# A change to a kernel

A Trainium2 kernel in raw Bass. Each change is traced through the code before it is run; then its result is given, and at the end why.

## The inputs

From the reference program:

~~~python
kernel_name = 'mk_audio_tower_d1_tok_audfeat256_r4_088b6a'
~~~

The reference program's inputs, by name, type and shape:

~~~text
x: float32 [16, 4, 375]
L0_tok_conv_w: float32 [9, 4, 4, 3]
L0_tok_conv_b: float32 [9, 4]
L0_tok_bn_gamma: float32 [9, 4]
L0_tok_bn_beta: float32 [9, 4]
L0_tok_bn_mean: float32 [9, 4]
L0_tok_bn_var: float32 [9, 4]
L0_tok_out_w: float32 [64, 4, 1]
L0_tok_out_b: float32 [64]
L0_attn_ln_gamma: float32 [64]
L0_attn_ln_beta: float32 [64]
L0_attn_W_qkv: float32 [768, 64]
L0_attn_W_gate: float32 [256, 64]
L0_attn_b_gate: float32 [256]
L0_attn_W_final: float32 [64, 256]
L0_attn_b_final: float32 [64]
L0_ffn_weight: float32 [1, 8, 64, 64]
L0_ffn_proj_w: float32 [8, 64]
L0_ffn_proj_b: float32 [8]
L0_ffn_scale: float32 [1, 1, 64]
~~~

## The kernel

This version passes the check below. Parts that the changes do not touch are left out, as marked.

~~~python
from contextlib import ExitStack
import concourse.bass as bass
from concourse import mybir
F32 = mybir.dt.float32
F16 = mybir.dt.float16
ALU = mybir.AluOpType
ACT = mybir.ActivationFunctionType
AX = mybir.AxisListType
B, CH, N = 16, 4, 375
BLOCKS, TAPS = 9, 3
C = 64
HEADS, D = 8, 32
INNER = HEADS * D
TP, TT = 125, 3
TPAD = TP + 1
HG = 2
E, PATTERNS = 8, 256
PAIRS = C // 2
LOOKS = PAIRS // 2
EPS = 1e-5
SCALE = float(D) ** -0.5
BASE = 256.0
ROUND = 1.5 * 2.0 ** 23
BC = B * CH
CUT = 188
GROUPS = HG * TT
NEG = -1
PLAN = [
    [["tokT", "R3", "look0"], ["q0", "k0", "sum"]],
    [["q1", "k1"], ["final", "look1", "look2"]],
    [["gate0", "look3"], ["gate1", "look4", "v01"]],
    [["v2", "look5", "R0", "look6"], ["sgnT", "look7", "look8"]],
    [["look9", "R1", "look10"], ["logit", "look11", "look12"]],
    [["one0", "look13", "R2"], ["one1", "look14", "look15"]],
]
STAGE = {"tokT": "P", "q0": "P", "q1": "P", "k0": "P", "k1": "P", "gate0": "P", "gate1": "P",
         "v01": "P", "v2": "P", "final": "F", "sgnT": "F", "logit": "F", "one0": "F", "one1": "F",
         "R0": "X", "R1": "X", "R2": "X", "R3": "Y", "sum": "Y"}
STAGE.update({f"look{i}": "X" for i in range(LOOKS)})
FREED_BY_ACT = {"gate0", "gate1", "sgnT", "one0", "one1", "v01", "v2"}
def uses_of(stages):
    return [n for g in PLAN for h in g for n in h if STAGE[n] in stages and n[0] != "R"]
class Ring:
    def __init__(self, stages, used, by_act, by_dve, even, before):
        self.names, self.used, self.by_act, self.by_dve, self.even = uses_of(stages), used, by_act, by_dve, even
        self.before = before
    def bank(self, name):
        return (self.names.index(name) + self.even) % 2
    def filled(self, name):
        return self.used + self.names.index(name) + 1
    def freed(self, name):
        i = self.names.index(name)
        act = name in FREED_BY_ACT
        n = sum((x in FREED_BY_ACT) == act for x in self.names[:i + 1])
        return (self.by_act if act else self.by_dve) + n
    def previous(self, name):
        i = self.names.index(name)
# ... lines 58 to 69 left out
        later = self.before[self.before.index(p) + 1:]
        n = sum((x in FREED_BY_ACT) == act for x in later)
        return act, (self.by_act if act else self.by_dve) - n
def build(nc, x, conv_w, conv_p, out_w, ln_g, ln_b, w_in, gate_b, w_fin, fin_b, experts, proj_w, proj_b,
          scale, c_ident, c_sel, c_sum, c_pat, c_score, c_bias, out):
    with ExitStack() as ctx:
        def sb(name, shape, dt=F32):
            return ctx.enter_context(nc.sbuf_tensor(name, shape, dt))
        def psum(name, shape, dt=F32):
            return ctx.enter_context(nc.psum_tensor(name, shape, dt))
        def sem(name):
            return ctx.enter_context(nc.semaphore(name))
        scores = psum("scores", [128, 2, 2, 512])
        attend = psum("attend", [128, 512])
        packed = psum("packed", [128, 512])
        work = psum("work", [128, 2, 512])
# ... lines 86 to 116 left out
        H = sb("H", [TP, B, TT, C])
# ... lines 118 to 121 left out
        table = sb("table", [128, 2, PAIRS * C], F16)
# ... lines 123 to 127 left out
        stack = [sb(f"stack{i}", [128, 2, 4, HG, N], F16) for i in range(2)]
        vv = [sb(f"vv{i}", [TP, TT, INNER]) for i in range(2)]
        gate = [sb(f"gate{i}", [128, HG, N]) for i in range(2)]
        mx = sb("mx", [TP, 2, 4])
        probs = sb("probs", [TP, 2, 4, N])
        rs = sb("rs", [TP, 2, 4])
        ri = sb("ri", [TP, 2, 4])
        vn = sb("vn", [TP, 2, 4, D])
        att = sb("att", [128, HG, N])
        x3 = [sb(f"x3_{i}", [TP, TT, C]) for i in range(2)]
        c3 = sb("c3", [TP, TT, C])
        q3 = sb("q3", [TP, TT, C])
        z3 = sb("z3", [TP, TT, C])
        st3 = sb("st3", [TP, 4, TT])
        zsg = sb("zsg", [TP, 2, TT, 2, C], F16)
        zxT = [sb(f"zxT{i}", [128, 2, N], F16) for i in range(2)]
        bits = sb("bits", [E, N], F16)
        onehot = [sb(f"onehot{i}", [128, 2, N], F16) for i in range(2)]
        prod = sb("prod", [128, 8, N], F16)
        pk = sb("pk", [128, N])
        dig = sb("dig", [TP, TT, PAIRS])
        yy = sb("yy", [TP, TT, PAIRS, 2])
        yo = sb("yo", [TP, TT, C])
        ld_conv, ld_x, ld_ow, ld_ex, ld_w, ld_c = (sem(n) for n in ("ld_conv", "ld_x", "ld_ow", "ld_ex", "ld_w", "ld_c"))
        consts_set = sem("consts_set")
        ones_set = sem("ones_set")
        bn_ready = sem("bn_ready")
        conv_done = sem("conv_done")
        relu_lo, relu_hi = sem("relu_lo"), sem("relu_hi")
        shifted = sem("shifted")
# ... lines 158 to 164 left out
        work_full, work_act, work_dve = sem("work_full"), sem("work_act"), sem("work_dve")
        zn_ready, pool_link, dve_link = sem("zn_ready"), sem("pool_link"), sem("dve_link")
        high_ready, stacked = sem("high_ready"), sem("stacked")
        scored, max_ready, exp_done = sem("scored"), sem("max_ready"), sem("exp_done")
        sum_inverse, v_ready, av_done, gated = sem("sum_inverse"), sem("v_ready"), sem("av_done"), sem("gated")
# ... lines 170 to 176 left out
        STEPS = B + 3
        LOOP0, LOOP1 = 4, 14
        def stages(s):
            on = {"P": 0 <= s + 1 < B, "F": 0 <= s - 1 < B, "X": 0 <= s - 2 < B, "Y": 0 <= s - 3 < B}
            return "".join(k for k in on if on[k])
# ... lines 182 to 184 left out
        def run_steps(eng, step):
            used = by_act = by_dve = 0
            before = []
            s = -1
            while s < STEPS:
                st = stages(s)
                names = uses_of(st)
                if s == LOOP0:
                    turns = (LOOP1 - LOOP0) // 2
                    with eng.Fori(0, turns) as j:
                        for k in range(2):
                            ring = Ring(st, j * (2 * len(full)) + (used + k * len(full)),
                                        j * (2 * per_act) + (by_act + k * per_act),
                                        j * (2 * per_dve) + (by_dve + k * per_dve),
                                        (used + k * len(full)) % 2, before[-2:] if k == 0 else names[-2:])
                            step(j * 2 + (s + k), (s + k) % 2, st + "A", ring)
                    used, by_act, by_dve = (used + 2 * turns * len(full), by_act + 2 * turns * per_act,
                                            by_dve + 2 * turns * per_dve)
                    s = LOOP1
                else:
                    step(s, s % 2, st + ("A" if 0 <= s < B else ""),
                         Ring(st, used, by_act, by_dve, used % 2, before[-2:]))
                    used += len(names)
                    by_act += sum(n in FREED_BY_ACT for n in names)
                    by_dve += sum(n not in FREED_BY_ACT for n in names)
                    s += 1
                before = before + names
        def transposed_tiles(bank):
            return work[:, bank, :].bitcast(F16)[:, 0:2 * TT * TPAD].rearrange("p (i n) -> p i n", n=TPAD)[:, :, 0:TP]
        def geq(eng, semaphore, count):
            if not isinstance(count, int) or count > 0:
                eng.wait_ge(semaphore, count)
        @block.sync
        def _(sp):
            sp.dma_start(xa[0][0:BC, :], x).then_inc(ld_x, 16)
            sp.dma_start(cw[:], conv_w).then_inc(ld_conv, 16)
            sp.dma_start(cp[:], conv_p).then_inc(ld_conv, 16)
            sp.dma_start(pat[:], c_pat).then_inc(ld_ex, 16)
            sp.dma_start(ex[:], experts).then_inc(ld_ex, 16)
            sp.dma_start(ow[:], out_w).then_inc(ld_ow, 16)
            for r in range(2):
                sp.dma_start(w32[C * r:C * r + C, :], w_in).then_inc(ld_w, 16)
                sp.dma_start(pw32[C * r:C * r + C, :], proj_w).then_inc(ld_w, 16)
            sp.dma_start(wf[:], w_fin).then_inc(ld_w, 16)
            sp.dma_start(gb[:], gate_b).then_inc(ld_w, 16)
            for dst, src in ((ident, c_ident), (sel, c_sel), (sums, c_sum), (score, c_score), (sbias, c_bias),
                             (pb, proj_b)):
                sp.dma_start(dst[:], src).then_inc(ld_c, 16)
            for dst, src in ((lng, ln_g), (lnb, ln_b), (finb, fin_b), (scl, scale)):
                sp.dma_start(dst[:], src.partition_broadcast(TP)).then_inc(ld_c, 16)
            def step(s, par, st, ring):
                if "Y" in st:
                    dst = out[s - 3:s - 2] if isinstance(s, int) else out[bass.ds(sp.snap(s - 3), 1)]
                    sp.wait_ge(y_ready, s - 3 + 1)
                    sp.dma_start(dst.rearrange("o (p t) c -> (o p) t c", t=TT), yo[:]).then_inc(stored, 16)
                if "P" in st:
                    b = s + 1
                    sp.wait_ge(work_dve, ring.freed("k1"))
                    geq(sp, stacked, 256 * b)
                    for r in range(4):
                        qi, ki = r // 2, 2 + r % 2
                        for h in range(4):
                            sp.dma_start(stack[1 - par][D * r:D * r + D, :, h, :, :],
                                         qk[D * h:D * h + D, qi:ki + 1:ki - qi, :, :]).then_inc(stacked, 16)
            run_steps(sp, step)
            sp.wait_ge(stored, 16 * B)
        @block.tensor
        def _(pe):
            def table_mm(i):
                bank = (attend, packed)[i % 2]
                if i == 0:
                    pe.wait_ge(ld_ex, 32)
                if i >= 2:
                    pe.wait_ge(sg_ready, i - 1)
                hp, dg, ch = i // 8, i // 4 % 2, i % 4
                pe.matmul(bank[:], pat[:, 128 * hp:128 * hp + 128], ex[:, dg, 512 * ch:512 * ch + 512],
                          start=True, stop=True).then_inc(tab_done, 1)
            pe.wait_ge(ld_conv, 32)
            pe.wait_ge(ld_x, 16)
            for n in range(BLOCKS):
# ... lines 265 to 269 left out
                for t in range(TAPS):
                    for c in range(2):
# ... lines 272 to 275 left out
                        mm = pe.matmul(scores[BC * c:BC * c + BC, n % 2, 0, lo - cuts[c][0]:hi - cuts[c][0]],
                                       cw[:, n * TAPS + k, :], cur[0:BC, lo - sh:hi - sh],
                                       start=(t == 0), stop=(t == len(spans[c]) - 1), skip_group_check=True)
                mm.then_inc(conv_done, 1)
                table_mm(n)
            pe.wait_ge(x_ready, BLOCKS)
            pe.wait_ge(ones_set, 2)
            pe.wait_ge(ld_ow, 16)
            for i in range(2 * TT):
# ... lines 285 to 287 left out
                pe.matmul(scores[0:TP, i % 4 // 2, i % 2, :], xa[BLOCKS % 2][:, t:N:TT], ow[:, 512 * bh:512 * bh + 512],
                          start=True, stop=True).then_inc(h_done, 1)
            for i in range(BLOCKS, 16):
                table_mm(i)
# ... lines 292 to 296 left out
            def step(s, par, st, ring):
                nxt = 1 - par
                def open_bank(name):
                    prev = ring.previous(name)
                    if prev:
                        pe.wait_ge(work_act if prev[0] else work_dve, prev[1])
                    return work[:, ring.bank(name), :]
                def tokT():
                    pe.wait_ge(zn_ready, s + 2)
                    o = open_bank("tokT").bitcast(F16)
                    for i in range(2):
                        for t in range(TT):
                            mm = pe.transpose(o[:, TPAD * (TT * i + t):TPAD * (TT * i + t) + TP],
                                              zsp[nxt][:, i, t, :, :].rearrange("p a c -> p (a c)"), ident[0:TP, 0:TP])
                    mm.then_inc(work_full, 1)
                def feature_major(name, col, src):
                    if name == "q0":
                        pe.wait_ge(work_dve, ring.freed("tokT"))
                    o = open_bank(name)
                    pe.matmul(o[:, 0:N], wh[:, col:col + 128], znT[:, src, :], start=True, stop=False)
                    pe.matmul(o[:, 0:N], wl[:, col:col + 128], znT[:, src, :], start=False, stop=True).then_inc(work_full, 1)
                def token_major(name, tiles):
                    o = open_bank(name)
                    for j, t in enumerate(tiles):
                        for w in (wh, wl):
                            mm = pe.matmul(o[0:TP, INNER * j:INNER * j + INNER], znT[:, 1, TP * t:TP * t + TP],
                                           w[:, 2 * INNER:3 * INNER], start=(w is wh), stop=(w is wl))
                    mm.then_inc(work_full, 1)
                def final():
                    pe.wait_ge(gated, 2 * (s - 1) + 2)
                    o = open_bank("final")
                    for t in range(TT):
                        for g in range(HG):
                            mm = pe.matmul(o[0:TP, C * t:C * t + C], att[:, g, TP * t:TP * t + TP], wfh[:, g, :],
                                           start=(g == 0), stop=(g == HG - 1))
                    mm.then_inc(work_full, 1)
                def sgnT():
                    pe.wait_ge(split_ready, s)
                    pe.wait_ge(sign_ready, s)
                    o = open_bank("sgnT").bitcast(F16)
                    for i in range(2):
                        for t in range(TT):
                            mm = pe.transpose(o[:, TPAD * (TT * i + t):TPAD * (TT * i + t) + TP],
                                              zsg[:, i, t, :, :].rearrange("p a c -> p (a c)"), ident[0:TP, 0:TP])
                    mm.then_inc(work_full, 1)
                def logit():
                    pe.wait_ge(work_act, ring.freed("sgnT"))
                    o = open_bank("logit")
                    pe.matmul(o[0:E, 0:N], pwh[:], zxT[nxt][:, 0, :], start=True, stop=False)
                    pe.matmul(o[0:E, 0:N], pwl[:], zxT[nxt][:, 0, :], start=False, stop=True).then_inc(work_full, 1)
                def one(i):
                    if i == 0:
                        pe.wait_ge(work_dve, ring.freed("logit"))
                    o = open_bank(f"one{i}")
                    pe.matmul(o[:, 0:N], score[:, 128 * i:128 * i + 128], bits[:], start=True,
                              stop=True).then_inc(work_full, 1)
                def look(r):
                    o = open_bank(f"look{r}")
                    pe.matmul(o[:, 0:N], table[:, 0, 128 * r:128 * r + 128], onehot[par][:, 0, :], start=True, stop=False)
                    pe.matmul(o[:, 0:N], table[:, 1, 128 * r:128 * r + 128], onehot[par][:, 1, :], start=False,
                              stop=True).then_inc(work_full, 1)
                def reduce(q, b):
                    if q == 0:
                        geq(pe, pk_copied, b)
                    if q < 3:
                        pe.wait_ge(work_dve, ring.freed(f"look{4 * q + 3}"))
                    for c in range(4):
                        r = 4 * q + c
                        mm = pe.matmul(packed[32 * c:32 * c + 32, 0:N], sel[:, r, :], prod[:, r % 8, :],
                                       start=(q == 0), stop=(q == 3), skip_group_check=True)
                    mm.then_inc(reduced, 1)
                def total():
                    pe.wait_ge(pk_copied, s - 2)
                    o = open_bank("sum")
                    for t in range(TT):
                        mm = pe.matmul(o[0:TP, PAIRS * t:PAIRS * t + PAIRS], pk[:, TP * t:TP * t + TP], sums[:],
                                       start=True, stop=True)
                    mm.then_inc(work_full, 1)
                def last_reduce():
                    pe.wait_ge(work_dve, ring.by_dve)
                    reduce(3, s - 3)
                def sum_queries(b, g, slot):
                    pe.wait_ge(v_ready, 6 * b + g + 1)
                    if g % TT == 0:
                        geq(pe, gated, 2 * b + g // TT)
                    for h in range(4):
                        mm = pe.matmul(attend[32 * h:32 * h + 32, 0:N], vn[:, slot, h, :], probs[:, slot, h, :],
                                       start=(g % TT == 0), stop=(g % TT == TT - 1), skip_group_check=True)
                    mm.then_inc(av_done, 1)
                todo = {"tokT": tokT, "q0": lambda: feature_major("q0", 0, 1), "q1": lambda: feature_major("q1", 128, 1),
                        "k0": lambda: feature_major("k0", INNER, 1), "k1": lambda: feature_major("k1", INNER + 128, 1),
                        "gate0": lambda: feature_major("gate0", 3 * INNER, 0),
                        "gate1": lambda: feature_major("gate1", 3 * INNER + 128, 0),
                        "v01": lambda: token_major("v01", (0, 1)), "v2": lambda: token_major("v2", (2,)),
                        "final": final, "sgnT": sgnT, "logit": logit, "one0": lambda: one(0), "one1": lambda: one(1),
                        "R0": lambda: reduce(0, s - 2), "R1": lambda: reduce(1, s - 2), "R2": lambda: reduce(2, s - 2),
                        "R3": last_reduce, "sum": total}
                for r in range(LOOKS):
                    todo[f"look{r}"] = lambda r=r: look(r)
                if "A" in st:
                    pe.wait_ge(stacked, 256 * (s + 1))
                for g in range(GROUPS):
                    hg, t = g // TT, g % TT
                    for p in range(2):
                        if "A" in st:
                            geq(pe, exp_done, 24 * s + 4 * (g - 1) + 2 * p + 2)
                            for h in range(2):
                                mm = pe.matmul(scores[0:TP, p, h, 0:N], stack[par][:, 0, 2 * p + h, hg, TP * t:TP * t + TP],
                                               stack[par][:, 1, 2 * p + h, hg, :], start=True, stop=True)
                            mm.then_inc(scored, 1)
                        for name in PLAN[g][p]:
                            if STAGE[name] in st:
                                todo[name]()
                        if p == 1:
                            if g == 0 and "F" in st:
                                sum_queries(s - 1, 5, 1)
                            if g > 0 and "A" in st:
                                sum_queries(s, g - 1, (g - 1) % 2)
            run_steps(pe, step)
        @block.scalar
        def _(act):
            def table_sign(i):
                act.wait_ge(tab_done, i + 1)
                hp, dg, ch = i // 8, i // 4 % 2, i % 4
                act.activation(sg[:, hp, dg, 512 * ch:512 * ch + 512], (attend, packed)[i % 2][:],
                               ACT.Sign).then_inc(sg_ready, 1)
            act.wait_ge(ld_conv, 32)
            for n in range(BLOCKS):
                act.wait_ge(conv_done, n + 1)
                act.activation(hr[:, CUT:N], scores[BC:2 * BC, n % 2, 0, 0:N - CUT], ACT.Relu,
                               bias=cp[BC:2 * BC, 0, n:n + 1]).then_inc(relu_hi, 1)
                table_sign(n)
            for i in range(1, 2 * TT, 2):
# ... lines 430 to 440 left out
            def step(s, par, st, ring):
                nxt = 1 - par
                def high(i):
                    name = ("q0", "q1", "k0", "k1")[i]
                    if name == "q0":
                        geq(act, stacked, 256 * (s + 1))
                    act.wait_ge(work_full, ring.filled(name))
                    act.activation(qk[:, 2 * (i // 2), i % 2, :], work[:, ring.bank(name), 0:N], ACT.Copy,
                                   scale=(-SCALE if i < 2 else 1.0)).then_inc(high_ready, 1)
                def gates(i):
                    name = f"gate{i}"
                    if i == 0:
                        geq(act, gated, 2 * s)
                    act.wait_ge(work_full, ring.filled(name))
                    act.activation(gate[nxt][:, i, :], work[:, ring.bank(name), 0:N], ACT.Tanh, bias=gbh[:, i:i + 1],
                                   scale=0.5).then_inc(work_act, 1)
                def values(name, t, n):
                    if name == "v01":
                        geq(act, v_ready, 6 * s)
                    act.wait_ge(work_full, ring.filled(name))
                    act.activation(vv[nxt][:, t:t + n, :].rearrange("p t c -> p (t c)"),
                                   work[0:TP, ring.bank(name), 0:INNER * n], ACT.Copy).then_inc(work_act, 1)
                def sign():
                    act.wait_ge(cen_ready, s)
                    for r in range(2):
                        a = act.activation(zsg[:, 1, :, r, :], c3[:], ACT.Sign)
                    a.then_inc(sign_ready, 1)
                def transposed():
                    act.wait_ge(work_full, ring.filled("sgnT"))
                    act.activation(zxT[nxt][:].rearrange("p a (t n) -> p (a t) n", t=TT),
                                   transposed_tiles(ring.bank("sgnT")), ACT.Copy).then_inc(work_act, 1)
                def one(i):
                    name = f"one{i}"
                    act.wait_ge(work_full, ring.filled(name))
                    act.activation(onehot[nxt][:, i, :], work[:, ring.bank(name), 0:N], ACT.Relu,
                                   bias=sbias[:, i:i + 1]).then_inc(work_act, 1)
                def copy_packed():
                    act.wait_ge(reduced, 4 * (s - 3) + 4)
                    act.activation(pk[:], packed[:, 0:N], ACT.Copy).then_inc(pk_copied, 1)
                todo = {"q0": lambda: high(0), "q1": lambda: high(1), "k0": lambda: high(2), "k1": lambda: high(3),
                        "gate0": lambda: gates(0), "gate1": lambda: gates(1), "v01": lambda: values("v01", 0, 2),
                        "v2": lambda: values("v2", 2, 1), "sgnT": transposed, "one0": lambda: one(0),
                        "one1": lambda: one(1), "R3": copy_packed}
                for g in range(GROUPS):
                    for p in range(2):
                        if "A" in st:
                            act.wait_ge(max_ready, 12 * s + 2 * g + p + 1)
                            if p == 0:
                                geq(act, av_done, 6 * s + g - 1)
                            for h in range(2):
                                i = 2 * p + h
                                act.activation(probs[:, g % 2, i, :], scores[0:TP, p, h, 0:N], ACT.Exp, scale=-1.0,
                                               bias=mx[:, g % 2, i:i + 1],
                                               accum_out=rs[:, g % 2, i:i + 1]).then_inc(exp_done, 1)
                        for name in PLAN[g][p]:
                            if STAGE[name] in st and name in todo:
                                todo[name]()
                        if g == 2 and p == 0 and "F" in st:
                            sign()
            run_steps(act, step)
        @block.vector
        def _(dve):
            link = [0]
            def then(ins):
                link[0] += 1
                ins.then_inc(dve_link, 1)
                dve.wait_ge(dve_link, link[0])
            for i in range(2):
                dve.memset(xa[i][BC:BC + 1, :], 1.0).then_inc(ones_set, 1)
            dve.wait_ge(ld_conv, 32)
            for n in range(BLOCKS):
                cur, new = xa[n % 2], xa[(n + 1) % 2]
                dve.wait_ge(conv_done, n + 1)
                dve.tensor_scalar(hr[:, 0:CUT], scores[0:BC, n % 2, 0, 0:CUT], cp[0:BC, 0, n:n + 1], 0.0,
                                  ALU.add, ALU.max).then_inc(relu_lo, 1)
                dve.wait_ge(relu_lo, n + 1)
                dve.wait_ge(relu_hi, n + 1)
                dve.wait_ge(shifted, n + 1)
                dve.scalar_tensor_tensor(new[0:BC, :], hr[:], bn_s[:, n:n + 1], xt[:], ALU.mult, ALU.add).then_inc(x_ready, 1)
            for i in range(0, 2 * TT, 2):
                t, bh = i // 2, i % 2
                dve.wait_ge(h_done, i + 1)
                dve.tensor_copy(H[:, 8 * bh:8 * bh + 8, t, :],
                                scores[0:TP, i % 4 // 2, 0, :].rearrange("p (b c) -> p b c", c=C)).then_inc(h_copied_v, 1)
            dve.wait_ge(h_copied_v, TT)
            dve.wait_ge(h_copied_a, TT)
            s1, v1, m1 = stat[:, 0], stat[:, 1], stat[:, 4]
            dve.tensor_reduce(s1, H[:], AX.X, ALU.add).then_inc(ln_v, 1)
            dve.wait_ge(ln_v, 1)
            dve.scalar_tensor_tensor(cen[:].rearrange("p b t c -> p (b t) c"),
# ... lines 531 to 538 left out
            dve.wait_ge(ln_a, 1)
            dve.tensor_reduce(v1, sq[:], AX.X, ALU.add).then_inc(ln_v, 1)
            dve.wait_ge(sg_ready, 16)
            dve.scalar_tensor_tensor(table[:], sg[:, :, 1, :], BASE, sg[:, :, 0, :], ALU.mult, ALU.add).then_inc(tab_ready, 1)
            dve.wait_ge(ld_c, 160)
            def step(s, par, st, ring):
                nxt = 1 - par
                def tokT():
                    dve.wait_ge(work_full, ring.filled("tokT"))
                    dve.tensor_copy(znT[:].rearrange("p a (t n) -> p (a t) n", t=TT),
                                    transposed_tiles(ring.bank("tokT"))).then_inc(work_dve, 1)
                def low(i):
                    name = ("q0", "q1", "k0", "k1")[i]
                    dve.wait_ge(high_ready, 4 * (s + 1) + (1, 3, 2, 4)[i])
                    dve.scalar_tensor_tensor(qk[:, 2 * (i // 2) + 1, i % 2, :], work[:, ring.bank(name), 0:N],
                                             (-SCALE if i < 2 else 1.0), qk[:, 2 * (i // 2), i % 2, :], ALU.mult,
                                             ALU.subtract).then_inc(work_dve, 1)
                def final():
                    dve.wait_ge(work_full, ring.filled("final"))
                    if "Y" in st or "X" in st:
                        geq(dve, y_ready, s - 2)
                    hz = H[:, bass.ds(s - 1, 1)] if not isinstance(s, int) else H[:, s - 1:s]
                    xr = x3[nxt][:].rearrange("p t c -> p (t c)")
                    dve.tensor_tensor(xr, work[0:TP, ring.bank("final"), 0:TT * C],
                                      hz.rearrange("p o t c -> p (o t c)"), ALU.add).then_inc(work_dve, 1)
                    dve.wait_ge(work_dve, ring.freed("final"))
                    dve.tensor_reduce(st3[:, 0], x3[nxt][:], AX.X, ALU.add).then_inc(cen_sum, 1)
                    dve.wait_ge(cen_sum, s)
                    dve.scalar_tensor_tensor(c3[:], st3[:, 0].unsqueeze(2).to_broadcast([TP, TT, C]), -1.0 / C, x3[nxt][:],
                                             ALU.mult, ALU.add).then_inc(cen_ready, 1)
                def variance():
                    dve.wait_ge(sq_ready, s)
                    dve.tensor_reduce(st3[:, 1], q3[:], AX.X, ALU.add).then_inc(var_ready, 1)
                    dve.wait_ge(var_ready, 2 * (s - 1) + 1)
                    dve.tensor_scalar(st3[:, 2], st3[:, 1], 1.0 / C, EPS, ALU.mult, ALU.add).then_inc(var_ready, 1)
                def logit():
                    dve.wait_ge(work_full, ring.filled("logit"))
                    dve.tensor_scalar(bits[:], work[0:E, ring.bank("logit"), 0:N], pb[:], 0.0, ALU.add,
                                      ALU.is_gt).then_inc(work_dve, 1)
                def look(r):
                    name = f"look{r}"
                    dve.wait_ge(work_full, ring.filled(name))
                    if r % 4 == 0:
                        geq(dve, reduced, 4 * (s - 2) + r // 4 - 1)
                    dve.tensor_tensor(prod[:, r % 8, :], work[:, ring.bank(name), 0:N], zxT[par][:, 1, :],
                                      ALU.mult).then_inc(work_dve, 1)
                def unpack():
                    dve.wait_ge(work_full, ring.filled("sum"))
                    geq(dve, y_ready, s - 3)
                    o = work[0:TP, ring.bank("sum"), 0:TT * PAIRS].rearrange("p (t c) -> p t c", t=TT)
                    dve.tensor_scalar(dig[:], o, 1.0 / BASE, ROUND, ALU.mult, ALU.add).then_inc(digits, 1)
                    dve.wait_ge(digits, 2 * (s - 3) + 1)
                    dve.tensor_scalar(yy[:, :, :, 1], dig[:], -ROUND, None, ALU.add).then_inc(digits, 1)
                    dve.wait_ge(digits, 2 * (s - 3) + 2)
                    dve.scalar_tensor_tensor(yy[:, :, :, 0], yy[:, :, :, 1], -BASE, o, ALU.mult, ALU.add).then_inc(work_dve, 1)
                todo = {"tokT": tokT, "q0": lambda: low(0), "q1": lambda: low(1), "k0": lambda: low(2),
                        "k1": lambda: low(3), "final": final, "logit": logit, "sum": unpack}
                for r in range(LOOKS):
                    todo[f"look{r}"] = lambda r=r: look(r)
                def inverse(b, slot, g):
                    dve.wait_ge(exp_done, 24 * b + 4 * g + 4)
                    dve.reciprocal(ri[:, slot, :], rs[:, slot, :]).then_inc(sum_inverse, 1)
                def apply_gate(b, hg, which):
                    dve.wait_ge(av_done, 6 * b + TT * hg + TT)
                    dve.scalar_tensor_tensor(att[:, hg, :], gate[which][:, hg, :], 1.0, attend[:, 0:N], ALU.add,
                                             ALU.mult).then_inc(gated, 1)
                for g in range(GROUPS):
                    for p in range(2):
                        if "A" in st:
                            dve.wait_ge(scored, 12 * s + 2 * g + p + 1)
                            dve.tensor_reduce(mx[:, g % 2, 2 * p:2 * p + 2], scores[0:TP, p, :, 0:N], AX.X,
                                              ALU.min).then_inc(max_ready, 1)
                        if p == 0:
                            if g == 0 and "F" in st:
                                inverse(s - 1, 1, 5)
                            if g > 0 and "A" in st:
                                inverse(s, (g - 1) % 2, g - 1)
                        for name in PLAN[g][p]:
                            if STAGE[name] in st and name in todo:
                                todo[name]()
                        if g == 0 and p == 1 and "F" in st:
                            apply_gate(s - 1, 1, nxt)
                        if g == 3 and p == 1 and "A" in st:
                            apply_gate(s, 0, par)
                        if g == 2 and p == 0 and "F" in st:
                            variance()
            run_steps(dve, step)
        @block.gpsimd
        def _(pool):
            link = [0]
            pool.memset(half[:], -0.5).then_inc(consts_set, 1)
            pool.wait_ge(consts_set, 1)
            pool.wait_ge(ld_conv, 32)
            pool.tensor_scalar(bn_s[:], cp[0:BC, 4, :], EPS, None, ALU.add).then_inc(bn_ready, 1)
            pool.wait_ge(bn_ready, 1)
            pool.tensor_tensor(bn_t[:], bn_s[:], half[0:BC, 0:BLOCKS], ALU.pow).then_inc(bn_ready, 1)
            pool.wait_ge(bn_ready, 2)
            pool.tensor_tensor(bn_s[:], bn_t[:], cp[0:BC, 1, :], ALU.mult).then_inc(bn_ready, 1)
# ... lines 637 to 647 left out
            def chain(ins):
                link[0] += 1
                ins.then_inc(ln_p, 1)
                pool.wait_ge(ln_p, link[0])
# ... lines 652 to 658 left out
            pool.wait_ge(ld_c, 160)
            def normalise(b, par):
                def one_b(a):
                    return a[:, bass.ds(b, 1)] if not isinstance(b, int) else a[:, b:b + 1]
                def wide(v):
                    return v.rearrange("p o t -> p (o t)").unsqueeze(2).to_broadcast([TP, TT, C])
                def rows(v):
                    return v[:].unsqueeze(1).to_broadcast([TP, TT, C])
                zt, nt = zn[:, 0], zn[:, 1]
                high = [zsp[par][:, i, :, 0, :] for i in range(2)]
                low = [zsp[par][:, i, :, 1, :] for i in range(2)]
                hb = one_b(H).rearrange("p o t c -> p (o t) c")
                k = 9 * b
                geq(pool, pool_link, k)
                geq(pool, zn_ready, b)
                def nxt(ins, i):
                    ins.then_inc(pool_link, 1)
                    pool.wait_ge(pool_link, k + i)
                cb, r1b = one_b(cen).rearrange("p o t c -> p (o t) c"), wide(one_b(stat[:, 2]))
                pool.tensor_tensor(high[0], cb, r1b, ALU.mult).then_inc(pool_link, 1)
                nxt(pool.tensor_tensor(zt, cb, r1b, ALU.mult), 2)
                nxt(pool.tensor_tensor(tmp[:], zt, wide(one_b(stat[:, 3])), ALU.mult), 3)
                nxt(pool.tensor_tensor(nt, tmp[:], rows(lng), ALU.mult), 4)
                pool.tensor_tensor(high[1], nt, rows(lnb), ALU.add).then_inc(pool_link, 1)
                pool.tensor_tensor(tmp[:], zt, rows(finb), ALU.add).then_inc(pool_link, 1)
                nxt(pool.tensor_tensor(nt, nt, rows(lnb), ALU.add), 7)
                pool.tensor_tensor(hb, hb, tmp[:], ALU.add).then_inc(pool_link, 1)
                pool.tensor_tensor(low[0], zt, high[0], ALU.subtract).then_inc(pool_link, 1)
                pool.tensor_tensor(low[1], nt, high[1], ALU.subtract).then_inc(zn_ready, 1)
            normalise(0, 0)
            def step(s, par, st, ring):
                nxt = 1 - par
                def scale_values(b, g, slot, which):
                    pool.wait_ge(sum_inverse, 6 * b + g + 1)
                    geq(pool, av_done, 6 * b + g - 1)
                    hg, t = g // TT, g % TT
                    pool.tensor_tensor(vn[:, slot], vv[which][:, t, 128 * hg:128 * hg + 128].rearrange("p (h d) -> p h d", d=D),
                                       ri[:, slot, :].unsqueeze(2).to_broadcast([TP, 4, D]), ALU.mult).then_inc(v_ready, 1)
                def square():
                    pool.wait_ge(cen_ready, s)
                    pool.tensor_tensor(q3[:], c3[:], c3[:], ALU.mult).then_inc(sq_ready, 1)
                def norm3():
                    k = 3 * (s - 1)
                    pool.wait_ge(var_ready, 2 * s)
                    geq(pool, split_ready, s - 1)
                    pool.tensor_tensor(st3[:, 3], st3[:, 2], half[0:TP, 0:TT], ALU.pow).then_inc(norm_link, 1)
                    pool.wait_ge(norm_link, k + 1)
                    wide = st3[:, 3].unsqueeze(2).to_broadcast([TP, TT, C])
                    pool.tensor_tensor(zsg[:, 0, :, 0, :], c3[:], wide, ALU.mult).then_inc(norm_link, 1)
                    pool.tensor_tensor(z3[:], c3[:], wide, ALU.mult).then_inc(norm_link, 1)
                    pool.wait_ge(norm_link, k + 3)
                    pool.tensor_tensor(zsg[:, 0, :, 1, :], z3[:], zsg[:, 0, :, 0, :], ALU.subtract).then_inc(split_ready, 1)
                def output():
                    pool.wait_ge(work_dve, ring.freed("sum"))
                    geq(pool, stored, 16 * (s - 3))
                    y3 = yy[:].rearrange("p t c g -> p t (c g)")
                    pool.tensor_tensor(yo[:], y3, scl[:].unsqueeze(1).to_broadcast([TP, TT, C]), ALU.mult).then_inc(out_link, 1)
                    pool.wait_ge(out_link, s - 2)
                    pool.tensor_tensor(yo[:], yo[:], x3[nxt][:], ALU.add).then_inc(y_ready, 1)
                if "F" in st:
                    scale_values(s - 1, 5, 1, nxt)
                if "Y" in st:
                    output()
                if "A" in st:
                    scale_values(s, 0, 0, par)
                if "F" in st:
                    square()
                if "A" in st:
                    scale_values(s, 1, 1, par)
                if "F" in st:
                    norm3()
                if "A" in st:
                    scale_values(s, 2, 0, par)
                if not isinstance(s, int) or s + 2 < B:
                    normalise(s + 2, par)
                if "A" in st:
                    for g in range(3, 5):
                        scale_values(s, g, g % 2, par)
            run_steps(pool, step)
_ORDER = ["x", "conv_w", "conv_p", "out_w", "ln_g", "ln_b", "w_in", "gate_b", "w_fin", "fin_b", "experts",
          "proj_w", "proj_b", "scale", "c_ident", "c_sel", "c_sum", "c_pat", "c_score", "c_bias"]
def kernel(**a):
    import numpy as np
    import concourse.bacc as bacc
    from concourse.bass_utils import run_bass_kernel_spmd
    f = {k: np.ascontiguousarray(v) for k, v in a.items()}
    z = lambda *s: np.zeros(s, np.float32)
    conv = z(BC, BLOCKS * TAPS, BC)
    ow = z(BC + 1, B * C)
    cwt = f["L0_tok_conv_w"].transpose(2, 0, 3, 1).reshape(CH, BLOCKS * TAPS, CH)
# ... lines 749 to 752 left out
    par = np.stack([f["L0_tok_conv_b"], f["L0_tok_bn_gamma"], f["L0_tok_bn_beta"], f["L0_tok_bn_mean"],
                    f["L0_tok_bn_var"]])
    cp = np.ascontiguousarray(np.tile(par.transpose(2, 0, 1), (2 * B, 1, 1)))
# ... lines 756 to 762 left out
    sums = np.tile(np.eye(PAIRS, dtype=np.float32), (4, 1))
    bit = ((np.arange(PATTERNS)[None, :] >> np.arange(E)[:, None]) & 1).astype(np.float32)
    score = (2 * (2 * bit - 1)).astype(np.float16)
    bias = (-(2 * bit - 1).sum(0) - (E - 1)).reshape(2, 128).T
# ... lines 767 to 776 left out
    for name in _ORDER:
        v = np.ascontiguousarray(given[name])
        arrays[f"in_{name}"] = v
        args.append(nc.dram_tensor(f"in_{name}", v.shape, mybir.dt.from_np(v.dtype), kind="ExternalInput").ap())
    args.append(nc.dram_tensor("out_0", (B, N, C), F32, kind="ExternalOutput").ap())
# ... lines 782 to 785 left out
~~~

## The check

Each version is built for the chip and then run in the instruction-level simulator with its race detector on. The run must end, and the outputs must be finite and agree with the reference within bounds. A version can fail by a data race, a semaphore race, a deadlock, NaN or inf, wrong values, a read of memory that it has not written, or a refusal by the build. The simulator fills memory that was never written with NaN and refuses most reads of bytes that still belong to an earlier tile.

## Change 1, to the kernel above

~~~diff
--- before.py
+++ after.py
@@ -24,22 +24,33 @@
 BC = B * CH
 CUT = 188
 GROUPS = HG * TT
-NEG = -1
+ACT_LATER, DVE_LATER = 0, 1
+SIGN_AT, VAR_AT, GATE_AT = 5, 5, 2
 PLAN = [
-    [["tokT", "R3", "look0"], ["q0", "k0", "sum"]],
-    [["q1", "k1"], ["final", "look1", "look2"]],
-    [["gate0", "look3"], ["gate1", "look4", "v01"]],
-    [["v2", "look5", "R0", "look6"], ["sgnT", "look7", "look8"]],
-    [["look9", "R1", "look10"], ["logit", "look11", "look12"]],
-    [["one0", "look13", "R2"], ["one1", "look14", "look15"]],
+    ["R3", "tokT", "one0", "one1"], ["q0", "k0", "sum"],
+    ["q1", "k1", "look0"], ["final", "look1", "look2"],
+    ["gate0", "look3", "R0"], ["look4", "gate1", "look5"],
+    ["v01", "look6", "look7"], ["R1", "v2", "look8"],
+    ["sgnT", "look9", "look10"], ["look11", "look12", "R2"],
+    ["logit", "look13"], ["look14", "look15"],
 ]
+HALVES = len(PLAN)
 STAGE = {"tokT": "P", "q0": "P", "q1": "P", "k0": "P", "k1": "P", "gate0": "P", "gate1": "P",
-         "v01": "P", "v2": "P", "final": "F", "sgnT": "F", "logit": "F", "one0": "F", "one1": "F",
+         "v01": "P", "v2": "P", "final": "F", "sgnT": "F", "logit": "F", "one0": "X", "one1": "X",
          "R0": "X", "R1": "X", "R2": "X", "R3": "Y", "sum": "Y"}
 STAGE.update({f"look{i}": "X" for i in range(LOOKS)})
 FREED_BY_ACT = {"gate0", "gate1", "sgnT", "one0", "one1", "v01", "v2"}
 def uses_of(stages):
-    return [n for g in PLAN for h in g for n in h if STAGE[n] in stages and n[0] != "R"]
+    return [n for row in PLAN for n in row if STAGE[n] in stages and n[0] != "R"]
+def rows_later(todo, stages, later):
+    rows = [[] for _ in PLAN]
+    at = 0
+    for h, row in enumerate(PLAN):
+        for n in row:
+            if STAGE[n] in stages and n in todo:
+                at = max(at, min(h + later(n), HALVES - 1))
+                rows[at].append(n)
+    return rows
 class Ring:
     def __init__(self, stages, used, by_act, by_dve, even, before):
         self.names, self.used, self.by_act, self.by_dve, self.even = uses_of(stages), used, by_act, by_dve, even
@@ -142,7 +153,7 @@
         zsg = sb("zsg", [TP, 2, TT, 2, C], F16)
         zxT = [sb(f"zxT{i}", [128, 2, N], F16) for i in range(2)]
         bits = sb("bits", [E, N], F16)
-        onehot = [sb(f"onehot{i}", [128, 2, N], F16) for i in range(2)]
+        onehot = sb("onehot", [128, 2, N], F16)
         prod = sb("prod", [128, 8, N], F16)
         pk = sb("pk", [128, N])
         dig = sb("dig", [TP, TT, PAIRS])
@@ -346,14 +357,16 @@
                     pe.matmul(o[0:E, 0:N], pwl[:], zxT[nxt][:, 0, :], start=False, stop=True).then_inc(work_full, 1)
                 def one(i):
                     if i == 0:
-                        pe.wait_ge(work_dve, ring.freed("logit"))
+                        pe.wait_ge(work_dve, ring.by_dve)
                     o = open_bank(f"one{i}")
                     pe.matmul(o[:, 0:N], score[:, 128 * i:128 * i + 128], bits[:], start=True,
                               stop=True).then_inc(work_full, 1)
                 def look(r):
+                    if r == 0:
+                        pe.wait_ge(work_act, ring.freed("one1"))
                     o = open_bank(f"look{r}")
-                    pe.matmul(o[:, 0:N], table[:, 0, 128 * r:128 * r + 128], onehot[par][:, 0, :], start=True, stop=False)
-                    pe.matmul(o[:, 0:N], table[:, 1, 128 * r:128 * r + 128], onehot[par][:, 1, :], start=False,
+                    pe.matmul(o[:, 0:N], table[:, 0, 128 * r:128 * r + 128], onehot[:, 0, :], start=True, stop=False)
+                    pe.matmul(o[:, 0:N], table[:, 1, 128 * r:128 * r + 128], onehot[:, 1, :], start=False,
                               stop=True).then_inc(work_full, 1)
                 def reduce(q, b):
                     if q == 0:
@@ -393,25 +406,26 @@
                         "R3": last_reduce, "sum": total}
                 for r in range(LOOKS):
                     todo[f"look{r}"] = lambda r=r: look(r)
-                if "A" in st:
-                    pe.wait_ge(stacked, 256 * (s + 1))
-                for g in range(GROUPS):
-                    hg, t = g // TT, g % TT
-                    for p in range(2):
-                        if "A" in st:
-                            geq(pe, exp_done, 24 * s + 4 * (g - 1) + 2 * p + 2)
-                            for h in range(2):
-                                mm = pe.matmul(scores[0:TP, p, h, 0:N], stack[par][:, 0, 2 * p + h, hg, TP * t:TP * t + TP],
-                                               stack[par][:, 1, 2 * p + h, hg, :], start=True, stop=True)
-                            mm.then_inc(scored, 1)
-                        for name in PLAN[g][p]:
-                            if STAGE[name] in st:
-                                todo[name]()
-                        if p == 1:
-                            if g == 0 and "F" in st:
-                                sum_queries(s - 1, 5, 1)
-                            if g > 0 and "A" in st:
-                                sum_queries(s, g - 1, (g - 1) % 2)
+                def scores_of(of, h, slots):
+                    geq(pe, exp_done, 2 * (12 * of + h) - 2)
+                    hg, t, p = h // 2 // TT, h // 2 % TT, h % 2
+                    for i in range(2):
+                        mm = pe.matmul(scores[0:TP, p, i, 0:N], slots[:, 0, 2 * p + i, hg, TP * t:TP * t + TP],
+                                       slots[:, 1, 2 * p + i, hg, :], start=True, stop=True)
+                    mm.then_inc(scored, 1)
+                for h in range(HALVES):
+                    if h == 1 and "F" in st:
+                        sum_queries(s - 1, 5, 1)
+                    if h > 1 and h % 2 == 1 and "A" in st:
+                        sum_queries(s, h // 2 - 1, (h // 2 - 1) % 2)
+                    if h < HALVES - 1 and "A" in st:
+                        scores_of(s, h + 1, stack[par])
+                    if h == HALVES - 1 and "P" in st:
+                        pe.wait_ge(stacked, 256 * (s + 2))
+                        scores_of(s + 1, 0, stack[nxt])
+                    for name in PLAN[h]:
+                        if STAGE[name] in st:
+                            todo[name]()
             run_steps(pe, step)
         @block.scalar
         def _(act):
@@ -472,7 +486,7 @@
                 def one(i):
                     name = f"one{i}"
                     act.wait_ge(work_full, ring.filled(name))
-                    act.activation(onehot[nxt][:, i, :], work[:, ring.bank(name), 0:N], ACT.Relu,
+                    act.activation(onehot[:, i, :], work[:, ring.bank(name), 0:N], ACT.Relu,
                                    bias=sbias[:, i:i + 1]).then_inc(work_act, 1)
                 def copy_packed():
                     act.wait_ge(reduced, 4 * (s - 3) + 4)
@@ -481,22 +495,21 @@
                         "gate0": lambda: gates(0), "gate1": lambda: gates(1), "v01": lambda: values("v01", 0, 2),
                         "v2": lambda: values("v2", 2, 1), "sgnT": transposed, "one0": lambda: one(0),
                         "one1": lambda: one(1), "R3": copy_packed}
-                for g in range(GROUPS):
-                    for p in range(2):
-                        if "A" in st:
-                            act.wait_ge(max_ready, 12 * s + 2 * g + p + 1)
-                            if p == 0:
-                                geq(act, av_done, 6 * s + g - 1)
-                            for h in range(2):
-                                i = 2 * p + h
-                                act.activation(probs[:, g % 2, i, :], scores[0:TP, p, h, 0:N], ACT.Exp, scale=-1.0,
-                                               bias=mx[:, g % 2, i:i + 1],
-                                               accum_out=rs[:, g % 2, i:i + 1]).then_inc(exp_done, 1)
-                        for name in PLAN[g][p]:
-                            if STAGE[name] in st and name in todo:
-                                todo[name]()
-                        if g == 2 and p == 0 and "F" in st:
-                            sign()
+                rows = rows_later(todo, st, lambda n: ACT_LATER)
+                for h in range(HALVES):
+                    g, p = h // 2, h % 2
+                    if "A" in st:
+                        act.wait_ge(max_ready, 12 * s + h + 1)
+                        if p == 0:
+                            geq(act, av_done, 6 * s + g - 1)
+                        for i in (2 * p, 2 * p + 1):
+                            act.activation(probs[:, g % 2, i, :], scores[0:TP, p, i % 2, 0:N], ACT.Exp, scale=-1.0,
+                                           bias=mx[:, g % 2, i:i + 1],
+                                           accum_out=rs[:, g % 2, i:i + 1]).then_inc(exp_done, 1)
+                    for name in rows[h]:
+                        todo[name]()
+                    if h == SIGN_AT and "F" in st:
+                        sign()
             run_steps(act, step)
         @block.vector
         def _(dve):
@@ -602,26 +615,25 @@
                     dve.wait_ge(av_done, 6 * b + TT * hg + TT)
                     dve.scalar_tensor_tensor(att[:, hg, :], gate[which][:, hg, :], 1.0, attend[:, 0:N], ALU.add,
                                              ALU.mult).then_inc(gated, 1)
-                for g in range(GROUPS):
-                    for p in range(2):
-                        if "A" in st:
-                            dve.wait_ge(scored, 12 * s + 2 * g + p + 1)
-                            dve.tensor_reduce(mx[:, g % 2, 2 * p:2 * p + 2], scores[0:TP, p, :, 0:N], AX.X,
-                                              ALU.min).then_inc(max_ready, 1)
-                        if p == 0:
-                            if g == 0 and "F" in st:
-                                inverse(s - 1, 1, 5)
-                            if g > 0 and "A" in st:
-                                inverse(s, (g - 1) % 2, g - 1)
-                        for name in PLAN[g][p]:
-                            if STAGE[name] in st and name in todo:
-                                todo[name]()
-                        if g == 0 and p == 1 and "F" in st:
-                            apply_gate(s - 1, 1, nxt)
-                        if g == 3 and p == 1 and "A" in st:
-                            apply_gate(s, 0, par)
-                        if g == 2 and p == 0 and "F" in st:
-                            variance()
+                rows = rows_later(todo, st, lambda n: DVE_LATER)
+                for h in range(HALVES):
+                    g, p = h // 2, h % 2
+                    if "A" in st:
+                        dve.wait_ge(scored, 12 * s + h + 1)
+                        dve.tensor_reduce(mx[:, g % 2, 2 * p:2 * p + 2], scores[0:TP, p, :, 0:N], AX.X,
+                                          ALU.min).then_inc(max_ready, 1)
+                    if h == 0 and "F" in st:
+                        inverse(s - 1, 1, 5)
+                    if h > 0 and p == 0 and "A" in st:
+                        inverse(s, (g - 1) % 2, g - 1)
+                    if h == GATE_AT and "F" in st:
+                        apply_gate(s - 1, 1, nxt)
+                    if h == GATE_AT + 6 and "A" in st:
+                        apply_gate(s, 0, par)
+                    for name in rows[h]:
+                        todo[name]()
+                    if h == VAR_AT and "F" in st:
+                        variance()
             run_steps(dve, step)
         @block.gpsimd
         def _(pool):
@@ -717,23 +729,23 @@
                     pool.tensor_tensor(yo[:], yo[:], x3[nxt][:], ALU.add).then_inc(y_ready, 1)
                 if "F" in st:
                     scale_values(s - 1, 5, 1, nxt)
+                if "A" in st:
+                    scale_values(s, 0, 0, par)
                 if "Y" in st:
                     output()
                 if "A" in st:
-                    scale_values(s, 0, 0, par)
+                    scale_values(s, 1, 1, par)
                 if "F" in st:
                     square()
-                if "A" in st:
-                    scale_values(s, 1, 1, par)
                 if "F" in st:
                     norm3()
                 if "A" in st:
-                    scale_values(s, 2, 0, par)
+                    for g in range(2, 4):
+                        scale_values(s, g, g % 2, par)
                 if not isinstance(s, int) or s + 2 < B:
                     normalise(s + 2, par)
                 if "A" in st:
-                    for g in range(3, 5):
-                        scale_values(s, g, g % 2, par)
+                    scale_values(s, 4, 0, par)
             run_steps(pool, step)
 _ORDER = ["x", "conv_w", "conv_p", "out_w", "ln_g", "ln_b", "w_in", "gate_b", "w_fin", "fin_b", "experts",
           "proj_w", "proj_b", "scale", "c_ident", "c_sel", "c_sum", "c_pat", "c_score", "c_bias"]
~~~

### Trace

1. Hunks in order.
   - Constants and `PLAN`: 12 flat rows. `one0` and `one1` move from stage F to X (one step later). New `rows_later` delays DVE work by one row.
   - `onehot` goes from two buffers to one.
   - PE `one`, `look`: `one(0)` waits `work_dve >= ring.by_dve`; `look(0)` waits `work_act >= ring.freed("one1")`.
   - PE loop: scores are issued one half ahead, half 0 of s+1 at the end of step s from `stack[nxt]`. `sum_queries` comes before scores and row work.
   - ACT and DVE loops: the same work through `rows[h]`, with `SIGN_AT`, `VAR_AT`, `GATE_AT`.
   - Pool: order of `output`, `scale_values`, `square`, `norm3`, `normalise`.

2. Ring totals. Full step: P has 9 names, F 3 (`final`, `sgnT`, `logit`), X 18, Y 1, so 31. Before: 9+5+16+1 = 31. ACT frees 7, DVE 24, unchanged. Two loop turns add 62, so bank parity holds. The loop's k=0 ring uses `before[-2:]`; step 3 is full and ends in look14, look15, as does every loop step. Part of `previous` and the `per_act` lines are left out; the printed tail subtracts later frees of the same class, and nothing in it depends on the old plan shape.

3. Do the engines free banks in ring order? `at = max(at, min(h + later(n), HALVES - 1))` never decreases, so order is kept. DVE rows: PLAN[0] at h=1, PLAN[9] at h=10, PLAN[10] and PLAN[11] both at h=11. `high_ready` offsets (1,3,2,4) match q0, k0, q1, k1 on ACT. Closed.

4. Scores look-ahead. With n = 12*of+h, the wait is `exp_done >= 2n-2`. Each half gives 2 increments, so halves 0..n-2 are finished; n-2 is the last user of `scores[:, p]`. n=0 and n=1 skip the wait; n=2 waits 2; s=5, h=3 gives n=63 and waits 124, which is 62 halves (0..61). Exp of n-2 waited for its own min, so the DVE read is finished too. No bank collision.
   Step -1, h=11: `stacked >= 256`, then scores of token 0 from `stack[0]`. The SP batch is 4*4 DMAs of 16, 256. These banks held the prologue results; the H copies precede the statistics, hence zn_ready, tokT, k1 and the stack DMA. Closed by that chain. Step 14 issues half 0 of token 15; step 15 lacks P and stops.

5. Can SP overwrite `stack` under a reader? Step s writes `stack[1-par]` after `ring.freed("k1")`. The last readers are scores of s-1, half 11, at PE h=10 of step s-1, ahead of k1 in PE order; the Trainium skill says matmuls complete in program order. The early read of token s+1 sits behind `stacked >= 256*(s+2)`. Closed.

6. Single `onehot`. Step s ACT writes it after `work_full >= filled("one0")`; old readers, looks of s-1, precede one0 on PE, so their reads are finished. New looks wait for one1's free: by_act+2, since one0 and one1 are the first two ACT frees. The old two buffers existed because F produced for the next step; now X produces and consumes together.
   `bits`: logit in step s-1 writes token s-2; one0 in step s waits every DVE free through step s-1, logit included. DVE logit of step s waits for work_full of a PE logit issued after one1. Tokens: X in steps 2..17, F in 1..16; token 15 gets bits in step 16 and one0 in step 17. Correct data.

7. `zxT`: looks read `zxT[par]` for token s-2, written in step s-1. sgnT writes `zxT[nxt]`, whose previous readers were looks of step s-1; PE waited for those through one0 or R3 (`ring.by_dve`) before sgnT where X or Y is active. In the first F steps there are no earlier looks. Closed.

8. `prod` and `packed`. look0 waits reduced 4(s-2)-1, the previous token's R2, last user of slots 0..3. look4 waits 4(s-2), R3 in row 0. look8 waits R0 (row 4), look12 waits R1 (row 7). R2 waits look11, placed before it in row 9. R0 waits `pk_copied >= s-2`, met by ACT's R3 copy in h=0. Accumulation order R0..R3 stays unbroken.

9. Deadlock, first half of step s.
   - one1 needs tokT freed: DVE h=1, needing scored half 1, issued at PE h=0. Open.
   - PE h=1: `sum_queries(s-1,5)` needs Pool's first call and DVE's h=0 inverse. Then scores 2, q0, k0; `sum` needs q0 freed at DVE h=2.
   - DVE h=2: scored 2 is issued; inverse needs ACT h=1 exps; ACT h=0 needs only row 0 of PE. `apply_gate(s-1,1)` needs av_done 6s, already issued at PE h=1. Open.
   - look2 needs final freed, DVE h=4; final waits y_ready s-2. Pool reaches `output` after scale(s,0), whose inverse is at DVE h=2 ahead of the rows; sum is freed in those rows. Open.
   - R0 needs look3 at DVE h=5, scored 5 issued at PE h=4. look5 needs look4 at DVE h=6, scored 6 issued at PE h=5.

10. Does `variance` at DVE h=5 close a circle? It needs `square`, behind scale(s,1), whose inverse is at DVE h=4 and av_done 6s is met; `cen_ready` comes from DVE h=4. norm3 needs only variance. scale(s,2) needs inverse at DVE h=6, and PE h=7 consumes it. ACT `sign` at h=5 needs cen_ready only. No circle.

11. Second half. PE h=7 does sum_queries(s,2); DVE h=8 gates on av_done 6s+3; PE h=9 then waits gated 2s+1. ACT h=8 and 10 wait av_done 6s+3 and 6s+4, given at PE h=7 and h=9. R2 needs DVE h=10: scored 10 is issued, inverse needs ACT h=9. PE h=11 waits v_ready 6s+5: scale(s,4) follows normalise, which waits only on Pool's own counters. Then stacked 256(s+2) depends on SP after y_ready and k1, both early, and exp_done 24s+22 on ACT h=10. look14 needs logit and look15 needs look13, both in DVE rows[11], scored 11 issued at PE h=10. Open.

12. Moved gates. `att[:,0]` is rewritten at DVE h=8 after DVE's own wait for final (h=4), proving PE's read done. `att[:,1]` at h=2 follows the previous final likewise. `gate[nxt]` rewrite waits gated 2s. `attend` restart waits gated. `rs` and `mx`: inverse(g-2) precedes min 2g, which exp 2g waits for; scored h implies exp of h-4. `ri`, `vn`: chained through av_done 6s+g-1.

13. Pool side. `zsp[par]` written by normalise(s+2) was read by tokT in step s-1; scale(s,0) depends on exps of step s, later than that. `x3[nxt]` rewrite waits y_ready s-2, after `output` read it. `c3`, `zsg`: PE sgnT of s-1 waited split_ready and sign_ready, and final comes after on PE. Drain steps 16 to 18 without A keep their F, X, Y partners; step 18 has R3 and sum only.

14. Weighing. No fault found. The riskiest access is the early score matmul of token s+1 inside step s; `pe.wait_ge(stacked, 256 * (s + 2))` and the exp_done wait close it. The single `onehot` is closed by PE order and the `one1` free. The remaining doubt lies in the left-out ring lines. The forecast is a pass.

Verdict before the run: it passes the check (chance of passing: 88 in 100).

### Result

The version passed the check.

## Why change 1 passed

A near version deadlocked:

~~~text
DeadlockException: Deadlock detected!
simulate(): machine quiescent with 9 timeline(s) still parked — deadlock:
  Core 0: DVE waits for PE, PE waits for PL, PL waits for DVE.
  The program has branches, so an instruction said to be still to come may never run.
  Core 0: DVE is stuck at I-3472 (TensorReduce, kernel.py:623): scored (Sem134) is 40 and must be >= 41. PE I-892 (Matmult, kernel.py:413) would add 1, but comes 6 instructions after I-885, where PE is stuck; 55 more instructions would add to it.
[cut]
~~~

From that version to this one:

~~~diff
--- before.py
+++ after.py
@@ -26,8 +26,8 @@
 GROUPS = HG * TT
 ACT_LATER, DVE_LATER = 0, 1
-SIGN_AT, VAR_AT, GATE_AT = 4, 5, 2
+SIGN_AT, VAR_AT, GATE_AT = 5, 5, 2
 PLAN = [
-    ["R3", "tokT", "one0", "one1"], ["q0", "k0", "look0"],
-    ["q1", "k1", "look1"], ["final", "sum", "look2"],
+    ["R3", "tokT", "one0", "one1"], ["q0", "k0", "sum"],
+    ["q1", "k1", "look0"], ["final", "look1", "look2"],
     ["gate0", "look3", "R0"], ["look4", "gate1", "look5"],
     ["v01", "look6", "look7"], ["R1", "v2", "look8"],
@@ -730,21 +730,21 @@
                 if "F" in st:
                     scale_values(s - 1, 5, 1, nxt)
+                if "A" in st:
+                    scale_values(s, 0, 0, par)
                 if "Y" in st:
                     output()
                 if "A" in st:
-                    scale_values(s, 0, 0, par)
+                    scale_values(s, 1, 1, par)
                 if "F" in st:
                     square()
-                if "A" in st:
-                    scale_values(s, 1, 1, par)
                 if "F" in st:
                     norm3()
                 if "A" in st:
-                    scale_values(s, 2, 0, par)
+                    for g in range(2, 4):
+                        scale_values(s, g, g % 2, par)
                 if not isinstance(s, int) or s + 2 < B:
                     normalise(s + 2, par)
                 if "A" in st:
-                    for g in range(3, 5):
-                        scale_values(s, g, g % 2, par)
+                    scale_values(s, 4, 0, par)
             run_steps(pool, step)
 _ORDER = ["x", "conv_w", "conv_p", "out_w", "ln_g", "ln_b", "w_in", "gate_b", "w_fin", "fin_b", "experts",
~~~

The easiest place to break is the ring of DVE, PE and Pool around `output()`. In the near version `"sum"` stood in `PLAN` row 3, so DVE, one row late, freed it in h=4. DVE first waits there for `12 * s + h + 1`; the message's 41 is s=3, h=4, and step 3 is the first with stage Y. PE issues that half in h=3, after `sum_queries(s, 0, 0)`, which needs `v_ready` 19. The near Pool order put `scale_values(s, 0, 0, par)` behind `output()`, which waits `ring.freed("sum")`. This is the message's cycle; the exact wait at I-885 is likely the `v_ready` one.

Now `["q0", "k0", "sum"]` frees `sum` in DVE h=2, whose scores PE issues in h=1, before that query sum. Pool also runs `scale_values(s, 0, 0, par)` before `output()`.

The row move guards a second cycle. In near row 3 `final` preceded `sum` on DVE, while `final` waits `y_ready` s-2, given only by this step's `output()`. The Pool swap alone would leave that one; the row move alone appears sufficient (neither was run). The rule comes from the code's waits and in-order streams; the message confirms the first cycle.

On a chip. No chip run of this version is shown, and a pass in the simulator leaves that open.

The trace in hindsight. Step 9 decided it: `sum` freed in DVE h=2, `final` in h=4, and `output` reached after scale(s,0), whose inverse needs ACT h=1 exps and, on DVE, stands behind scored half 2. It did not spell out the PE h=3 wait for `v_ready` 6s+1, but its facts close that wait. Recounted: 31 names with 7 ACT and 24 DVE frees, the 124 for n=63, 24s+22 for the next token's half 0, and the `reduced` targets of look0 to look12 all hold. One phrase in step 2 is wrong: a single turn of the `Fori` loop runs two steps and adds 62 uses, so two turns add 124; the parity it concludes still holds. Step 2 rested partly on the left-out lines of `previous` and the `per_act` setup. The pass settles that doubt for the simulator, along with the early scores from `stack[nxt]` and the single `onehot`.

To carry over. When rows of a cross-engine plan move and one engine runs them a row late, follow each wait of the in-order Pool stream back to the DVE row that frees it. Check that this row needs no scores that PE issues behind a result that the same Pool stream gives only after that wait, and that no earlier DVE wait in it needs that Pool work.
